# A change to a kernel

A Trainium2 kernel in raw Bass. Each change is traced through the code before it is run; then its result is given, and at the end why.

## The inputs

From the reference program:

~~~python
kernel_name = 'mk_prb_d1_jaxref_r8_b8db9f'
~~~

The reference program's inputs, by name, type and shape:

~~~text
L0_attn_x: float32 [4, 512, 256]
L0_attn_Wq: float32 [256, 256]
L0_attn_Wk: float32 [256, 16]
L0_attn_Wv: float32 [256, 16]
L0_attn_Wo: float32 [256, 256]
L0_attn_bo: float32 [256]
L0_ffn_router_w: float32 [256, 64]
L0_ffn_router_bias: float32 [64]
L0_ffn_wg: float32 [64, 256, 64]
L0_ffn_wu: float32 [64, 256, 64]
L0_ffn_wd: float32 [64, 64, 256]
L0_ffn_swg: float32 [2, 256, 256]
L0_ffn_swu: float32 [2, 256, 256]
L0_ffn_swd: float32 [2, 256, 256]
~~~

## The kernel

This version passes the check below. Parts that the changes do not touch are left out, as marked.

~~~python
import itertools
from contextlib import ExitStack
import numpy as np
import concourse.bass as bass
from concourse import mybir
B, L, D = 4, 512, 256
H, HD = 16, 16
ROT = HD // 4
WINDOW = 64
ROPE_BASE = 10000.0
MASKED = -1.0e9
E, F, TOPK = 64, 64, 4
S, HS = 2, 256
P = 128
NT = B * L // P
TPB = L // P
NC = D // P
QB = P // WINDOW
NBLK = NT * TOPK + E - 1
GS = 4
NGRP = -(-NBLK // GS)
NQK = (H + 1) * HD
NPROJ = NQK + HD + E
FC = S * HS // P
QPARTS = (0, 0, 0, 1, 1, 2)
KPARTS = (0, 1, 2, 0, 1, 0)
SROWS = len(QPARTS) * HD
MROWS = 2
QROWS = 16
EDGE = QROWS - 1
NQG = P // QROWS
NEAR = WINDOW + EDGE
KROWS = SROWS + MROWS + 2 * EDGE
GT = 4
WE = 2 * NC * F
EPS = 1e-5
LIFT = 2.0 ** 14
BEYOND, TAKEN = 3.0e38, -3.0e38
def layout_constants():
# ... lines 40 to 44 left out
    f32 = {
# ... lines 46 to 48 left out
        "ends": np.tile(P * np.arange(E), (P, 1)),
        "row": P * part[:, None],
    }
    b16 = {
# ... lines 53 to 55 left out
        "ramp": np.tile(np.arange(P), (P, 1)),
# ... lines 57 to 62 left out
    sees = np.tile(sees.reshape(2 * EDGE, 1, QROWS), (1, NQG * H, 1)).reshape(2 * EDGE, NQG * H * QROWS)
# ... lines 64 to 83 left out
SEMAPHORES = (
# ... lines 85 to 93 left out
def columns(t, widths):
    r, o = {}, 0
    for n, w in widths.items():
        r[n] = t[:, o:o + w]
        o += w
    return r
class Region:
    def __init__(self, t):
        self.t, self.o = t, 0
    def take(self, n, dt=mybir.dt.float32):
        wide = dt in (mybir.dt.float32, mybir.dt.int32, mybir.dt.uint32)
        words = n if wide else n // 2
        v = self.t[:, self.o:self.o + words]
        self.o += words
        assert self.o <= self.t.shape[1], (self.o, self.t.shape)
        return v if dt == mybir.dt.float32 else v.bitcast(dt)
def build(nc, x, Wq, Wk, Wv, Wo, bo, router_w, router_bias, wg, wu, wd, swg, swu, swd, c32, c16, edges, w32, w16, out):
    f32, bf16, f16 = mybir.dt.float32, mybir.dt.bfloat16, mybir.dt.float16
    i32, u32 = mybir.dt.int32, mybir.dt.uint32
    ALU, ACT, AX = mybir.AluOpType, mybir.ActivationFunctionType, mybir.AxisListType
    ctx = ExitStack()
    s = {n: ctx.enter_context(nc.semaphore("s_" + n)) for n in SEMAPHORES}
    def sb(name, shape, dt=f32):
        return ctx.enter_context(nc.sbuf_tensor(name, shape, dt))
    def in_steps(v, *dims):
        return bass.AP(v.tensor, v.offset, [list(v.ap[0])] + [list(d) for d in dims])
    psum = ctx.enter_context(nc.psum_tensor("bank", [P, 8 * 512], f32))
# ... lines 121 to 133 left out
    base_d = nc.dram_tensor("base_d", (NT, P, D), f32, kind="Internal").ap()
    xs_d = nc.dram_tensor("xs_d", (NT * P * TOPK, D), f32, kind="Internal").ap()
    y_d = nc.dram_tensor("y_d", (NBLK * P, D), f32, kind="Internal").ap()
# ... lines 137 to 151 left out
    EG = 8
    GW = EG * WE
# ... lines 154 to 159 left out
    VW = 2 * HD
# ... lines 161 to 165 left out
    krest = [ar.take(TPB * HD).rearrange("p (t d) -> p t d", d=HD) for _ in range(2)]
    wproj = ar.take(NC * NPROJ).rearrange("p (c n) -> p c n", c=NC)
    qrow = [ar.take(H * (SROWS + MROWS), bf16).rearrange("p (h n) -> p h n", h=H) for _ in range(2)]
    qtok = [r[:, :, 0:SROWS].rearrange("p h (c d) -> p h c d", d=HD) for r in qrow]
    rope = [ar.take(H * 2 * ROT).rearrange("p (h i d) -> p h i d", h=H, i=2) for _ in range(2)]
    rest = ar.take(H * HD).rearrange("p (h d) -> p h d", d=HD)
    SCORES_AT = ar.o // D
    NQ = 3
    qS = ar.take(NQ * H * P, bf16).rearrange("p (a u h q) -> p a u h q", a=NQ, u=NQG, h=H)
    kS = ar.take(2 * (WINDOW + P), bf16).rearrange("p (a n) -> p a n", a=2)
    v1 = ar.take(NT * VW).rearrange("p (t d) -> p t d", d=VW)
    probs = [ar.take(H * WINDOW) for _ in range(2)]
    oT = ar.take(4 * P).rearrange("p (g n) -> p g n", g=4)
    a_tok = ar.take(D)
    maxf = [ar.take(H) for _ in range(2)]
    negmax = [ar.take(MROWS * H, bf16).rearrange("p (m n) -> p m n", m=MROWS) for _ in range(2)]
    negmaxT = [ar.take(P, bf16) for _ in range(2)]
    rden = ar.take(H)
    last_negmaxT = ar.take(2 * P, bf16)
    wo_sb = ar.take(NC * D).rearrange("p (c d) -> p c d", c=NC)
    rt = Region(wdn)
    logit = rt.take(NT * E).rearrange("p (t e) -> p t e", e=E)
    biased = rt.take(NT * (E + TOPK)).rearrange("p (t e) -> p t e", e=E + TOPK)
    left_over = rt.take(NT * (E + TOPK)).rearrange("p (t e) -> p t e", e=E + TOPK)
    assert rt.o >= 3 * EG * P
    member = rt.take(NT * E, bf16).rearrange("p (t e) -> p t e", e=E)
    lifted = rt.take(NT * E).rearrange("p (t e) -> p t e", e=E)
    expo = rt.take(NT * E).rearrange("p (t e) -> p t e", e=E)
    pos8 = rt.take(NT * 8).rearrange("p (t k) -> p t k", k=8)
    gate8 = rt.take(NT * 8).rearrange("p (t k) -> p t k", k=8)
    expert, gate_of = [rt.take(NT * TOPK).rearrange("p (t k) -> p t k", k=TOPK) for _ in range(2)]
    kN = rt.take(3 * NQG * P, bf16).rearrange("p (a u n) -> p a u n", a=3, u=NQG)
    near_of = lambda T: 0 if T % TPB == 0 else 1 + (T - T // TPB - 1) % 2
    same = rt.take(NT * TOPK * TOPK).rearrange("p (t k i) -> p t k i", k=TOPK, i=TOPK)
    NX, NW = 8, 4
    rg = Region(spare)
    wcur = [rg.take(WE) for _ in range(NW)]
    used_up = Region(small)
    xrow = [rg.take(D) for _ in range(NX // 2)] + [used_up.take(D) for _ in range(NX // 2)]
    dcur = [used_up.take(P), rg.take(P)] + [cb[:, 2 * i * P:2 * (i + 1) * P].bitcast(f32) for i in range(2)]
    OTHER_DOWN = NT * TOPK // GS + 1
    bo_late = xrow[2]
    dcur_late = [x[:, h * P:(h + 1) * P] for x in xrow[0:2] for h in range(2)]
    down_weights_of = lambda G: dcur_late if G >= OTHER_DOWN and (G - OTHER_DOWN) % 2 == 0 else dcur
    sg = rg.take(GS * P)
    hT = [rg.take(GS * P) for _ in range(2)]
    yb = [rg.take(GS * D).rearrange("p (j d) -> p j d", d=D) for _ in range(2)]
    picks = kN[0:MROWS * NQG, near_of(NT - TPB)]
    PICKS_AT = NT - 2
    aTb = yb[1][:, 0, :].rearrange("p (c n) -> p c n", c=NC)
    ob = [yb[1][:, 1 + i, :] for i in range(2)]
    XB = NT * TOPK
    x_half = [xall[:, c * P:] for c in range(NC)]
    wall_v = wall[:, :].rearrange("p (e n) -> p e n", n=WE)
    wdn_v = wdn[:, :].rearrange("p (e d) -> p e d", d=P)
    GN = GT * P
    af = Region(xall)
    wsh = af.take(NC * 2 * S * HS).rearrange("p (c g n f) -> p c g n f", c=NC, g=2, n=S)
    wshd = af.take(FC * D).rearrange("p (k d) -> p k d", k=FC)
    LATE_AT = af.o // D + E - 1
    acc = af.take(NT * D).rearrange("p (t d) -> p t d", t=NT)
    ACC_AT = af.o // D + E - 1
    hs = [af.take(FC * GN).rearrange("p (k n) -> p k n", k=FC) for _ in range(2)]
    th, ah = [af.take(GN) for _ in range(2)], [af.take(GN) for _ in range(2)]
    yk = wall[:, 0:NT * TOPK * D].rearrange("p (t k d) -> p t k d", t=NT, k=TOPK)
    out_t = out.rearrange("b (t p) d -> (b t) p d", p=P)
    small_bank = bank[6]
    small16 = small_bank[:, :].bitcast(bf16)
    rows = lambda w: w.rearrange("(p c) n -> p c n", c=NC)
    PER_T = QB * 2
    LOADS = {"wproj": 3 * 16, "wsh": 2 * S * 16, "wo": 4 * 16, "w": 2 * NC * 16, "wdn": 2 * 16}
    XT = lambda T: (T + 1) * PER_T
    last_fill = 1 + 2 + 2
    NHID = NT // GT * FC
    def shared_units():
        for i in range(NHID):
            yield "hidden", i
            if FC <= i < NHID - 2:
                yield "project", i - FC
        for T in range(NHID - 2 - FC, NT):
            yield "project", T
    gate_bank = lambda i: bank[(0, 1, 3)[i % 3]]
    up_bank = lambda i: bank[(4, 2, 7)[i % 3]]
    shared_bank = lambda T: bank[5 + T % 2][:, 0:D]
    FETCH_FIRST = 4
    SUM_FIRST = (10, 11, 12)
    FIRST = 10
    ROUTE = ((1, 1, 1), (1, 0, 1))
    route_at = lambda T: ROUTE[T] if T < len(ROUTE) else (0, 0, 2 - T % 2 if T < 12 else 1)
    EXPERT_ROW, EXPONENTS, BIAS_AT = 13, 4, 18
    SCATTERED_AT = lambda T: 6 if T in (NT - 4, NT - 3) else 4
    NORM = ((0,), (1,), (2, 3))
    on_act = lambda T: T % TPB >= TPB // 2
    ready = lambda T: (s["normed_act" if on_act(T) else "normed"], T // TPB * (TPB // 2) + T % (TPB // 2) + 1)
    AHEAD = (2,)
    LATE_TILES = (((3,), (), (4, 5), (6,)), ((7,), (), (), (8,))) + tuple(((), (), (t,), ()) for t in range(9, NT))
    late_tile = lambda T, i: LATE_TILES[T][i] if T < len(LATE_TILES) else ()
    proj_bank = lambda T: bank[5 if T in (4, 6) else 7]
    KVR = P
    KV_AT = 2
    kvr_of = lambda T: psum[:, KV_AT * 512 + T * KVR:KV_AT * 512 + (T + 1) * KVR]
    kvr_of_tiles = lambda lo, hi: psum[:, KV_AT * 512 + lo * KVR:KV_AT * 512 + hi * KVR].rearrange("p (t n) -> p t n", n=KVR)
    BUSY = 18
    in_group = lambda G: range(G * GS, min((G + 1) * GS, NBLK))
    up_bank_of = lambda G: bank[1 + G % 2]
    y_banks = lambda G: ((bank[3], bank[5]), (bank[6], bank[7]))[G % 2]
    turn_bank = lambda b: bank[4 * (b % 2)]
    turned = lambda b: (s["gT_dve"] if b % 2 == 0 else s["gT_out"], b // 2 + 1)
    turns_of = lambda G: [[b for b in range(4 * G + 6 + 2 * k, 4 * G + 8 + 2 * k) if b < XB] for k in range(2)]
    stack_bank = lambda T: bank[4 if T else 7]
    def tensor(pe):
        small_reader = []
        wide_reader = []
        def wide_free():
            if wide_reader:
                sem, n = wide_reader[-1]
                pe.wait_ge(sem, n)
        def small_free():
            if small_reader:
                sem, n = small_reader[-1]
                pe.wait_ge(sem, n)
        def transpose_x(T):
            b, t = divmod(T, TPB)
            if T == 0:
                pe.wait_ge(s["c32"], 16)
            sem, n = ready(T)
            pe.wait_ge(sem, n)
            if T >= 2:
                pe.wait_ge(s["xT_out"], T - 1)
            pe.transpose(bank[T % 2][:, 0:P], x_n[b][:, t, 0::NC], ident)
            pe.transpose(bank[T % 2][:, P:2 * P], x_n[b][:, t, 1::NC], ident).then_inc(s["x_T"], 1)
        def keys_and_logits(T):
            if T == 0:
                pe.wait_ge(s["router"], 16)
                pe.wait_ge(s["wproj"], LOADS["wproj"])
            pe.wait_ge(s["xT_out"], T + 1)
            for c in range(NC):
                ins = pe.matmul(kvr_of(T)[:, 0:2 * HD + E], xnT[:, c, T * P:(T + 1) * P], wproj[:, c, H * HD:],
                                start=c == 0, stop=c == NC - 1)
            ins.then_inc(s["kvr"], 1)
        def kvr_read():
            pe.wait_ge(s["biased"], 2)
            pe.wait_ge(s["logit"], 2)
            pe.wait_ge(s["kv_out"], B)
        def busy():
            pe.wait_ge(s["fill"], 1)
            for _ in range(BUSY):
                pe.matmul(bank[4][0:SROWS, 0:5 * SROWS].rearrange("p (t n) -> p t n", n=SROWS), ktok[:, 0, 0:SROWS],
                          ktok[:, 0:5, 0:SROWS], start=True, stop=True)
        def project(T):
            if T == 4:
                kvr_read()
            if proj_bank(T) is bank[7]:
                wide_free()
                wide_reader.append((s["proj_q"], T + 1))
            elif T == 6:
                pe.wait_ge(s["proj_q"], 5)
            for c in range(NC):
                ins = pe.matmul(proj_bank(T)[:, 0:H * HD], xnT[:, c, T * P:(T + 1) * P], wproj[:, c, 0:H * HD],
                                start=c == 0, stop=c == NC - 1)
            ins.then_inc(s["proj"], 1)
        def stack(T, i):
            if T == 0 and i == 0:
                pe.wait_ge(s["c16"], 16)
                pe.wait_ge(s["fill"], 1 + 2)
            if i == 0:
                pe.wait_ge(s["q_left"], 2 * T + 2)
            if T == 0 and i == 0:
                wide_free()
                wide_reader.append((s["q_out"], 2))
            if T == 1 and i == 0:
                kvr_read()
            if T or i:
                pe.wait_ge(s["q_out"], 2 * T + i)
            o = stack_bank(T)[:, :].bitcast(bf16).rearrange("p (h n) -> p h n", n=P)
            for h in range(8):
                ins = pe.transpose(o[0:SROWS + MROWS, h, :], qrow[T % 2][:, 8 * i + h, :], identb)
            ins.then_inc(s["q_T"], 1)
        def stack_k(T):
            pe.wait_ge(s["k_split"], T // TPB + 1)
            small_free()
            pe.transpose(small16[0:SROWS + MROWS, 0:P], ktok[:, T, :], identb).then_inc(s["k_T"], 1)
            small_reader.append((s["k_out"], T + 1))
        def maxima(T, w):
            if w == 0:
                pe.wait_ge(s["k_near"], T + 1)
                pe.wait_ge(s["q_out"], 2 * T + 2)
            if T == 0 and w == 0:
                pe.wait_ge(s["edges"], 3 * 16)
            for e in range(2):
                n = PER_T * T + 2 * w + e
                if n >= 2:
                    pe.wait_ge(s["max"], n - 1)
                for i in range(4):
                    u, g = 4 * w + 2 * e + i // 2, i % 2
                    at = u % 4 * QROWS + 1
                    ins = pe.matmul(bank[e][:, i * NEAR:(i + 1) * NEAR],
                                    qS[0:KROWS, T % NQ, u, 8 * g:8 * g + 8, :].rearrange("p h q -> p (h q)"),
                                    kN[0:KROWS, near_of(T), u, at:at + NEAR], start=True, stop=True)
                ins.then_inc(s["by_query"], 1)
        def place(T):
            pe.wait_ge(s["mpart"], 2 * T + 2)
            small_free()
            maxima_of = negmax[T % 2].rearrange("p m n -> p (m n)")
            if T < NT - 1:
                pe.transpose(small16[0:MROWS * H, 0:P], maxima_of, identb).then_inc(s["max_T"], 1)
            else:
                for g in range(2):
                    ins = pe.transpose(small16[0:MROWS * NQG, g * P:(g + 1) * P], maxima_of[:, g::2], identb)
                ins.then_inc(s["max_T"], 1)
            small_reader.append((s["max_out"], T + 1))
        def scores(T, w, e):
            n = PER_T * T + 2 * w + e
            if w == 0 and e == 0:
                pe.wait_ge(s[f"placed{T % 2}"], (T // 2 + 1) * MROWS * 16)
            if n == 0:
                pe.wait_ge(s["rank_read"], 2)
            if n >= 2:
                pe.wait_ge(s["exp"], n - 1)
            for i in range(2):
                u = 4 * w + 2 * e + i
                ins = pe.matmul(bank[2 + e][:, i * 256:(i + 1) * 256], kN[0:KROWS, near_of(T), u, :],
                                qS[0:KROWS, T % NQ, u, :, :].rearrange("p h q -> p (h q)"), start=True, stop=True)
            ins.then_inc(s["by_key"], 1)
        def last_scores(w):
            T = NT - 1
            for e in range(2):
                pe.wait_ge(s["exp"], PER_T * T + 2 * w + e - 1)
                for i in range(2):
                    u = 4 * w + 2 * e + i
                    pe.matmul(bank[2 + e][:, i * 256:(i + 1) * 256], kN[0:KROWS, near_of(T), u, :],
                              qS[0:KROWS, T % NQ, u, :, :].rearrange("p h q -> p (h q)"), start=i == 0, stop=False,
                              skip_group_check=True)
# ... lines 399 to 408 left out
        def weigh(T, w):
            n = QB * T + w
            pe.wait_ge(s["exp"], 2 * n + 2)
            if w == 1:
                v = v0[:, T, :]
            else:
                v = v1[:, T, :]
                if T % TPB == 0:
                    pe.wait_ge(s[f"v1_{T // TPB}"], 32)
                if T:
                    pe.wait_ge(s["o_out"], T)
                else:
                    pe.wait_ge(s["proj_q"], 2 * TPB - 1)
                    pe.wait_ge(s["kv_out"], B)
            by_head = probs[n % 2].rearrange("p (u h q) -> p u h q", u=4, h=H)
            for j in range(4):
                ins = pe.matmul(bank[5][32 * j:32 * j + 32, w * 256:(w + 1) * 256], v,
                                by_head[:, :, 4 * j:4 * j + 4, :].rearrange("p u h q -> p u (h q)"), start=True, stop=True)
            ins.then_inc(s["weighted"], 1)
        def tokens(T):
            pe.wait_ge(s["o_out"], T + 1)
            small_free()
            for g in range(4):
                ins = pe.transpose(small_bank[:, g * P:(g + 1) * P], oT[:, g, :], ident)
            ins.then_inc(s["o_T"], 1)
            small_reader.append((s["a_tok"], T + 1))
        def attention(T):
            pe.wait_ge(s["a_tok"], T + 1)
            for c in range(NC):
                ins = pe.transpose(small_bank[:, c * P:(c + 1) * P], a_tok[:, c * P:(c + 1) * P], ident)
            ins.then_inc(s["a_T"], 1)
            small_reader.append((s["aT"], T + 1))
        def project_out(T):
            if T == 0:
                pe.wait_ge(s["wo"], LOADS["wo"])
            pe.wait_ge(s["aT"], T + 1)
            wide_free()
            for c in range(NC):
                ins = pe.matmul(bank[7][:, 0:D], aTb[:, c, :], wo_sb[:, c, :], start=c == 0, stop=c == NC - 1)
            ins.then_inc(s["attended"], 1)
            wide_reader.append((s["with_x"], T + 1))
        def totals():
            small_free()
            for i in range(2):
                pe.wait_ge(s["member"], i + 1)
                for t in range(8):
                    ins = pe.matmul(small_bank[:, i * E:(i + 1) * E], k16["ones"], member[:, 8 * i + t, :],
                                    start=t == 0, stop=t == 7)
            ins.then_inc(s["totals"], 1)
            small_reader.append((s["totals_read"], 1))
# ... lines 459 to 470 left out
        def expert_row():
            pe.wait_ge(s["diag"], 1)
            wide_free()
            pe.matmul(bank[7][:, 0:P], onesf, diag, start=True, stop=True).then_inc(s["expert_row"], 1)
            wide_reader.append((s["expert_read"], 1))
# ... lines 476 to 507 left out
                    ins.then_inc(s["projected"], 1)
        def turn(b):
            pe.wait_ge(s[f"xrow{b % NX}"], (b // NX + 1) * 16)
            if b >= 2:
                sem, n = turned(b - 2)
                pe.wait_ge(sem, n)
            elif b == 0:
                pe.wait_ge(s["max"], XT(NT - 1))
            else:
                pe.wait_ge(s["q_out"], 2 * NT)
            o = turn_bank(b)
            for c in range(NC):
                ins = pe.transpose(o[:, c * P:(c + 1) * P], xrow[b % NX][:, c::NC], ident)
            ins.then_inc(s["g_T"], 1)
        def turns(lo, hi):
            for b in range(lo, hi):
                turn(b)
        block_reg = [[ctx.enter_context(pe.register(f"block{n}_{i}")) for i in range(GS)] for n in range(2)]
        def find(G):
            if G == 0:
                pe.wait_ge(s["wslice"], 1)
            pe.load(block_reg[G % 2], wslice[0:1, 2, G * GS:(G + 1) * GS])
        def up(i):
            G, j = divmod(i, GS)
            if i == GS:
                pe.wait_ge(s["exp"], XT(NT - 1))
            if i < XB:
                sem, n = turned(i)
                pe.wait_ge(sem, n)
            pe.wait_ge(s["weights"], i + 1)
            o = pe.snap(block_reg[G % 2][j], min_val=0, max_val=(XB - 1) * D)
            for c in range(NC):
                ins = pe.matmul(up_bank_of(G)[:, j * P:(j + 1) * P], wcur[i % NW][:, c * 2 * F:(c + 1) * 2 * F],
                                x_half[c][:, bass.ds(o, P)], start=c == 0, stop=c == NC - 1)
            ins.then_inc(s["up"], 1)
        def ups(G):
            for i in in_group(G):
                up(i)
        def down(G):
            if G == 0:
                pe.wait_ge(s["o_out"], NT)
                pe.wait_ge(s["exp"], XT(NT - 1))
            if G == 1:
                pe.wait_ge(s["aT"], NT)
                pe.wait_ge(s["with_x"], NT)
            pe.wait_ge(s["h"], G + 1)
            pe.wait_ge(s["down_weights"], in_group(G).stop)
            if G >= 2:
                pe.wait_ge(s["y_out"], 2 * (G - 1))
            for i in in_group(G):
                j = i % GS
                for half, o in enumerate(y_banks(G)):
                    rows64 = slice(half * F, (half + 1) * F)
                    ins = pe.matmul(o[:, j * P:(j + 1) * P], hT[G % 2][rows64, j * P:(j + 1) * P],
                                    down_weights_of(G)[j][rows64, :],
                                    start=True, stop=True)
                    if i == in_group(G).stop - 1:
                        ins.then_inc(s["down"], 1)
        busy()
        for T in range(NT):
            transpose_x(T)
            if T >= 1:
                keys_and_logits(T - 1)
            if T in (2, 4):
                project(T // 2 - 1)
            if T == 12:
                stack(0, 0)
            if T == 13:
                stack_k(0)
            if T == 14:
                stack(0, 1)
        keys_and_logits(NT - 1)
        for t in AHEAD:
            project(t)
        stack_k(1)
        for T in range(NT):
            maxima(T, 0)
            for t in late_tile(T, 0):
                project(t)
            if T + 1 < NT:
                stack(T + 1, 0)
            for t in late_tile(T, 1):
                project(t)
            if T > 1:
                tokens(T - 2)
            maxima(T, 1)
            for t in late_tile(T, 2):
                project(t)
            if T == 0:
                totals()
                for i in range(2):
                    rank(i)
            if T:
                scores(T - 1, 0, 0)
                scores(T - 1, 0, 1)
            if T > 1:
                attention(T - 2)
            if T + 1 < NT:
                stack(T + 1, 1)
            if T:
                scores(T - 1, 1, 0)
                scores(T - 1, 1, 1)
            for t in late_tile(T, 3):
                project(t)
            place(T)
            if 0 < T < NT - 1:
                weigh(T - 1, 0)
                weigh(T - 1, 1)
            if T == EXPERT_ROW:
                expert_row()
            if T + 2 < NT:
                stack_k(T + 2)
            if 1 < T < NT - 1:
                project_out(T - 2)
        weigh(NT - 2, 0)
        last_scores(0)
        last_maxima(0)
        weigh(NT - 2, 1)
        project_out(NT - 3)
        turns(0, 2)
        last_scores(1)
        last_maxima(1)
        tokens(NT - 2)
        weigh(NT - 1, 0)
        turns(2, 4)
        weigh(NT - 1, 1)
        attention(NT - 2)
        turns(4, 6)
        project_out(NT - 2)
        tokens(NT - 1)
        find(0)
        up(0)
        up(1)
        turns(6, 8)
        up(2)
        up(3)
        find(1)
        attention(NT - 1)
        turns(8, FIRST)
        for G in range(1, NGRP + 1):
            if G == NGRP - 1:
                hidden(0, 0)
                down(G - 1)
            if G < NGRP:
                ups(G)
            if G < NGRP - 1:
                find(G + 1)
            if G == 1:
                project_out(NT - 1)
            for b in turns_of(G)[0]:
                turn(b)
            if G == NGRP:
                hidden(0, 1)
            if G != NGRP - 1:
                down(G - 1)
            for b in turns_of(G)[1]:
                turn(b)
        pe.wait_ge(s["with_x"], NT)
        shared()
    def scalar(act):
        act.dma_start(cf[:, :], c32).then_inc(s["c32"], 16)
        act.dma_start(wproj[:, :, NQK + HD:], rows(router_w)).then_inc(s["router"], 16)
        def root(n):
            ts = slice(NORM[n][0] * TPB, (NORM[n][-1] + 1) * TPB)
            act.wait_ge(s["var"], n + 1)
            act.activation(newt[:, ts], var[:, ts], ACT.Sqrt).then_inc(s["root"], 1)
        def normalize(T):
            b, t = divmod(T, TPB)
            n = min(b, 2)
            act.wait_ge(s["scaled"], 2 * n + 2)
            act.activation(x_n[b][:, t, :], x_in[b][:, t, :], ACT.Identity, bias=newt[:, T:T + 1],
                           scale=rstd[:, T:T + 1]).then_inc(s["normed_act"], 1)
        def copy_xT(T):
            act.wait_ge(s["x_T"], T + 1)
            act.activation(xnT[:, :, T * P:(T + 1) * P], bank[T % 2][:, 0:D].rearrange("p (c n) -> p c n", c=NC),
                           ACT.Copy).then_inc(s["xT_out"], 1)
        def copy_q(T):
            act.wait_ge(s["proj"], T + 1)
            act.activation(qkv[:, T, 0:H * HD], proj_bank(T)[:, 0:H * HD], ACT.Copy, scale=0.5).then_inc(s["proj_q"], 1)
        def copy_kv(b):
            ts = slice(b * TPB, (b + 1) * TPB)
            act.wait_ge(s["kvr"], ts.stop)
            act.activation(qkv[:, ts, H * HD:NQK + HD], kvr_of_tiles(ts.start, ts.stop)[:, :, 0:2 * HD], ACT.Copy,
                           scale=0.5).then_inc(s["kv_out"], 1)
        def copy_logits(i):
            act.wait_ge(s["biased"], i + 1)
            act.activation(logit[:, 8 * i:8 * i + 8, :], kvr_of_tiles(8 * i, 8 * i + 8)[:, :, 2 * HD:2 * HD + E],
                           ACT.Copy).then_inc(s["logit"], 1)
        def cast(T, part):
            q, qt = qk[:, T, 0:H, :], qtok[T % 2]
            n, first = QPARTS.count(part), QPARTS.index(part)
            if part == 0:
                if T >= 2:
                    act.wait_ge(s["q_T"], 2 * (T - 2) + 2)
                act.wait_ge(s["roped"], T + 1)
            else:
                act.wait_ge(s["q_left"], 2 * T + 1)
            source = q if part == 0 else rest
            act.activation(qt[:, :, first:first + n, :], source.unsqueeze(2).to_broadcast([P, H, n, HD]),
                           ACT.Copy).then_inc(s["q_part"], 1)
        def stack(T, i):
            act.wait_ge(s["q_T"], 2 * T + i + 1)
            if T >= NQ and i == 0:
                act.wait_ge(s["by_key"], XT(T - NQ))
            o = stack_bank(T)[:, :].bitcast(bf16).rearrange("p (h n) -> p h n", n=P)
            act.activation(qS[0:SROWS + MROWS, T % NQ, :, 8 * i:8 * i + 8, :].rearrange("p u h q -> p h u q"),
                           o[0:SROWS + MROWS].rearrange("p h (u q) -> p h u q", u=NQG), ACT.Copy).then_inc(s["q_out"], 1)
        def scores(T, w, e):
            n = QB * T + w
            if n >= 2 and e == 0:
                act.wait_ge(s["weighted"], n - 1)
            act.wait_ge(s["by_key"], 2 * n + e + 1)
            act.activation(probs[n % 2][:, e * 512:(e + 1) * 512], bank[2 + e][:, :], ACT.Exp).then_inc(s["exp"], 1)
        def attention(T):
            act.wait_ge(s["a_T"], T + 1)
            if T:
                act.wait_ge(s["attended"], T)
            act.activation(aTb, small_bank[:, 0:D].rearrange("p (c n) -> p c n", c=NC), ACT.Copy).then_inc(s["aT"], 1)
        def exponents():
            act.wait_ge(s["shifted"], 1)
            act.activation(expo, expo, ACT.Exp).then_inc(s["expo"], 1)
        def shared():
            for i in range(NHID):
                act.wait_ge(s["shared"], i + 1)
                if i >= 2:
                    act.wait_ge(s["ah"], i - 1)
                act.activation(th[i % 2], gate_bank(i), ACT.Tanh, scale=0.5).then_inc(s["th"], 1)
        def turn(b):
            if b == 1:
                act.wait_ge(s["q_left"], 2 * NT)
                act.wait_ge(s["weighted"], QB * (NT - 2))
            elif b == FIRST + 1:
                act.wait_ge(s["k_T"], NT)
                act.wait_ge(s["q_T"], 2 * NT)
                act.wait_ge(s["proj"], NT)
                act.wait_ge(s["weighted"], QB * NT)
            elif b in (SCORES_AT, SCORES_AT + 1):
                act.wait_ge(s["by_key"], XT(NT - 1))
                act.wait_ge(s["a_T"], NT)
                act.wait_ge(s["attended"], NT)
            act.wait_ge(s["g_T"], b + 1)
            act.activation(xall[:, b * D:(b + 1) * D], turn_bank(b)[:, 0:D], ACT.Copy).then_inc(s["gT_out"], 1)
        def silu(G):
            n = len(in_group(G)) * P
            act.wait_ge(s["up"], in_group(G).stop)
            if G:
                act.wait_ge(s["h"], G)
            act.activation(sg[0:F, 0:n], up_bank_of(G)[0:F, 0:n], ACT.Silu).then_inc(s["silu"], 1)
        def copy_y(G):
            n = len(in_group(G))
            act.wait_ge(s["down"], 2 * (G + 1))
            if G == 1:
                act.wait_ge(s["base_stored0"], NT // 2 * 16)
                act.wait_ge(s["base_stored1"], NT // 2 * 16)
            if G >= 2:
                act.wait_ge(s[f"y{G % 2}"], G // 2 * 16)
            for half, o in enumerate(y_banks(G)[0:2 if G < NGRP - 2 else 1]):
                act.activation(yb[G % 2][:, 0:n, half * P:(half + 1) * P], o[:, 0:n * P].rearrange("p (j d) -> p j d", d=P),
                               ACT.Copy).then_inc(s["y_out"], 1)
        act.wait_ge(s["v_fill"], 3)
        act.activation(unread[:, :], v1[:, 0, 0:1], ACT.Sqrt)
        root(0)
        normalize(2)
        normalize(3)
        for T in range(NT):
            if T in (5, 9, 13):
                copy_kv(T // TPB - 1)
            if T in (3, 5):
                copy_q(T // 2 - 1)
            copy_xT(T)
            if T == 2:
                root(1)
            if T == 3:
                normalize(6)
                normalize(7)
            if T == 7:
                root(2)
                normalize(10)
                normalize(11)
            if T in (9, 10):
                normalize(T + 5)
            if T == 5:
                cast(0, 0)
            if T == 8:
                cast(0, 1)
            if T == 12:
                cast(1, 0)
            if T == 13:
                stack(0, 0)
            if T == 14:
                cast(1, 1)
            if T == 15:
                stack(0, 1)
        copy_kv(B - 1)
        copy_logits(0)
        copy_q(AHEAD[0])
        copy_logits(1)
        for T in range(NT):
            for t in late_tile(T, 0):
                copy_q(t)
            if T + 2 < NT:
                cast(T + 2, 0)
            if T + 1 < NT:
                stack(T + 1, 0)
            for t in late_tile(T, 1):
                copy_q(t)
            if T + 2 < NT:
                cast(T + 2, 1)
            for t in late_tile(T, 2):
                copy_q(t)
            if T:
                scores(T - 1, 0, 0)
            if T > 1:
                attention(T - 2)
            if T:
                scores(T - 1, 0, 1)
                scores(T - 1, 1, 0)
                scores(T - 1, 1, 1)
            for t in late_tile(T, 3):
                copy_q(t)
            if T + 1 < NT:
                stack(T + 1, 1)
            if T == 0:
                act.wait_ge(s["c32"], 16)
                act.activation(unread[:, :], ident[:, 0:1], ACT.Exp)
            if T == EXPONENTS:
                exponents()
        scores(NT - 1, 0, 0)
        scores(NT - 1, 0, 1)
        turn(1)
        scores(NT - 1, 1, 0)
        scores(NT - 1, 1, 1)
        turn(3)
        attention(NT - 2)
        turn(5)
        act.activation(unread[:, :], ident[:, 0:1], ACT.Silu)
        turn(7)
        silu(0)
        attention(NT - 1)
        turn(9)
        for G in range(1, NGRP + 1):
            if G == NGRP - 1:
                copy_y(G - 1)
            if G < NGRP:
                silu(G)
            for b in turns_of(G)[0][1:]:
                turn(b)
            if G != NGRP - 1:
                copy_y(G - 1)
            for b in turns_of(G)[1][1:]:
                turn(b)
            if G == NGRP - 1:
                act.activation(unread[:, :], ident[:, 0:1], ACT.Tanh)
        shared()
    def vector(dve):
        rs_n = [0]
        def rs(ins):
            rs_n[0] += 1
            ins.then_inc(s["rs"], 1)
            dve.wait_ge(s["rs"], rs_n[0])
        def statistics(b, tiles):
            dve.wait_ge(s[f"x{b}"], 16)
            for t in tiles:
                dve.bn_stats(stats[:, b % 2 * TPB + t, :], x_in[b][:, t, :]).then_inc(s["stats"], 1)
        def moments(b):
            for t in range(TPB):
                dve.wait_ge(s["stats"], b * TPB + t + 1)
                dve.bn_aggr(mv[:, b * TPB + t, :], stats[:, b % 2 * TPB + t, :]).then_inc(s["moments"], 1)
        def variance(n):
            ts = slice(NORM[n][0] * TPB, (NORM[n][-1] + 1) * TPB)
            dve.wait_ge(s["moments"], ts.stop)
            dve.tensor_scalar(var[:, ts], mv[:, ts, 1], EPS, None, ALU.add).then_inc(s["var"], 1)
        def scale(n):
            ts = slice(NORM[n][0] * TPB, (NORM[n][-1] + 1) * TPB)
            dve.wait_ge(s["root"], n + 1)
            rs(dve.reciprocal(rstd[:, ts], newt[:, ts]))
            rs(dve.tensor_tensor(newt[:, ts], rstd[:, ts], rstd[:, ts], ALU.mult))
            rs(dve.tensor_tensor(newt[:, ts], newt[:, ts], var[:, ts], ALU.mult))
            rs(dve.tensor_scalar(newt[:, ts], newt[:, ts], -0.5, 1.5, ALU.mult, ALU.add))
            dve.tensor_tensor(rstd[:, ts], rstd[:, ts], newt[:, ts], ALU.mult).then_inc(s["scaled"], 1)
            dve.wait_ge(s["scaled"], 2 * n + 1)
            dve.scalar_tensor_tensor(newt[:, ts], mv[:, ts, 0], -1.0, rstd[:, ts], ALU.mult, ALU.mult).then_inc(s["scaled"], 1)
        def normalize(b, n):
            dve.wait_ge(s["scaled"], 2 * n + 1)
            for t in range(TPB // 2):
                T = b * TPB + t
                dve.tensor_scalar(x_n[b][:, t, :], x_in[b][:, t, :], mv[:, T, 0:1], rstd[:, T:T + 1],
                                  ALU.subtract, ALU.mult).then_inc(s["normed"], 1)
        def stack(T):
            dve.wait_ge(s["k_T"], T + 1)
            if T == 0:
                dve.wait_ge(s["fill"], last_fill)
            else:
                dve.wait_ge(s["k_near"], T)
            dve.tensor_copy(kS[0:SROWS + MROWS, T % 2, WINDOW:], small16[0:SROWS + MROWS, 0:P])
            dve.tensor_copy(kS[0:SROWS + MROWS, (T + 1) % 2, 0:WINDOW],
                            small16[0:SROWS + MROWS, P - WINDOW:P]).then_inc(s["k_out"], 1)
        def near(T):
            there = [t for t in range(T) if near_of(t) == near_of(T)]
            if there:
                dve.wait_ge(s["by_key"], XT(there[-1]))
            dve.wait_ge(s["k_out"], T + 1)
            to, of = kN[0:SROWS + MROWS, near_of(T)], kS[0:SROWS + MROWS, T % 2, :]
            n = WINDOW // QROWS
            dve.tensor_copy(in_steps(to, (n * P, QB), (P + QROWS, n), (1, NEAR + 1)),
                            in_steps(of, (WINDOW, QB), (QROWS, n), (1, NEAR + 1))).then_inc(s["k_near"], 1)
        def leave(T, part):
            q, qt = qk[:, T, 0:H, :], qtok[T % 2]
            dve.wait_ge(s["q_part"], 2 * T + part + 1)
            if part:
                dve.wait_ge(s["q_left"], 2 * T + 1)
            dve.tensor_tensor(qt[:, :, QPARTS.index(2), :] if part else rest, rest if part else q,
                              qt[:, :, QPARTS.index(part), :], ALU.subtract).then_inc(s["q_left"], 1)
        def maxima(T, w):
            for e in range(2):
                dve.wait_ge(s["by_query"], PER_T * T + 2 * w + e + 1)
                dve.tensor_reduce(maxf[T % 2][:, w * 8 + 4 * e:w * 8 + 4 * e + 4],
                                  bank[e][:, 0:4 * NEAR].rearrange("p (g n) -> p g n", g=4), AX.X, ALU.max,
                                  negate=True).then_inc(s["max"], 1)
        def split(T):
            m, f = negmax[T % 2], maxf[T % 2]
            dve.wait_ge(s["max"], XT(T))
            if T >= 2:
                dve.wait_ge(s["max_T"], T - 1)
            dve.tensor_copy(m[:, 0, :], f).then_inc(s["mpart"], 1)
            dve.wait_ge(s["mpart"], 2 * T + 1)
            dve.tensor_tensor(m[:, 1, :], f, m[:, 0, :], ALU.subtract).then_inc(s["mpart"], 1)
        def place(T):
            dve.wait_ge(s["max_T"], T + 1)
            if T >= 2:
                dve.wait_ge(s[f"placed{T % 2}"], T // 2 * MROWS * 16)
            if T < NT - 1:
                dve.tensor_copy(negmaxT[T % 2][0:MROWS * H, :], small16[0:MROWS * H, 0:P]).then_inc(s["max_out"], 1)
            else:
                dve.tensor_copy(last_negmaxT[0:MROWS * NQG, :], small16[0:MROWS * NQG, 0:2 * P]).then_inc(s["max_out"], 1)
        def output(T):
            dve.wait_ge(s["weighted"], QB * T + 2)
            if T:
                dve.wait_ge(s["o_T"], T)
            dve.tensor_copy(oT.rearrange("p g (a q) -> p a g q", q=QROWS),
                            bank[5][:, :].rearrange("p (a g q) -> p a g q", g=4, q=QROWS)).then_inc(s["o_out"], 1)
        def tokens(T):
            o = small_bank[:, :].rearrange("p (j c) -> p j c", c=2 * HD)
            dve.wait_ge(s["o_T"], T + 1)
            if T:
                dve.wait_ge(s["a_T"], T)
            dve.reciprocal(rden.unsqueeze(2), o[:, :, HD:HD + 1]).then_inc(s["rden"], 1)
            dve.wait_ge(s["rden"], T + 1)
            dve.tensor_tensor(a_tok.rearrange("p (j c) -> p j c", c=HD), o[:, :, 0:HD],
                              rden.unsqueeze(2).to_broadcast([P, H, HD]), ALU.mult).then_inc(s["a_tok"], 1)
        def add_x(T):
            b, t = divmod(T, TPB)
            dve.wait_ge(s["attended"], T + 1)
            if T >= 2:
                dve.wait_ge(s[f"base_stored{T % 2}"], T // 2 * 16)
            dve.tensor_tensor(ob[T % 2], bank[7][:, 0:D], x_in[b][:, t, :], ALU.add).then_inc(s["with_x"], 1)
# ... lines 964 to 979 left out
        def chain(ins):
            route_n[0] += 1
            ins.then_inc(s["route"], 1)
            dve.wait_ge(s["route"], route_n[0])
# ... lines 984 to 1081 left out
            dve.tensor_copy(erow, bank[7][:, 0:P]).then_inc(s["expert_read"], 1)
            dve.wait_ge(s["expert_read"], 1)
            chain(dve.tensor_scalar(wslice[0:1, 0, :], erow[0:1, :], float(WE), None, ALU.mult))
            yield
            chain(dve.tensor_scalar(wslice[0:1, 1, :], erow[0:1, :], float(P), None, ALU.mult))
            chain(dve.scalar_tensor_tensor(diag[0:1, :], erow[0:1, :], -1.0, k16["ramp"][0:1, :], ALU.mult, ALU.add))
            chain(dve.tensor_scalar(diag[0:1, :], diag[0:1, :], float(NT * TOPK - 1), None, ALU.min))
            dve.tensor_scalar(wslice[0:1, 2, :], diag[0:1, :], float(D), None, ALU.mult).then_inc(s["wslice"], 1)
        def hidden(G):
            n = len(in_group(G)) * P
            dve.wait_ge(s["silu"], G + 1)
            if G >= 2:
                dve.wait_ge(s["down"], 2 * (G - 1))
            for half in (slice(0, F), slice(F, P)):
                ins = dve.tensor_tensor(hT[G % 2][half, 0:n], up_bank_of(G)[F:P, 0:n], sg[0:F, 0:n], ALU.mult)
            ins.then_inc(s["h"], 1)
        def copy_last_y(G):
            n = len(in_group(G))
            dve.wait_ge(s["down"], 2 * (G + 1))
            dve.wait_ge(s[f"y{G % 2}"], G // 2 * 16)
            dve.tensor_copy(yb[G % 2][:, 0:n, P:2 * P], y_banks(G)[1][:, 0:n * P].rearrange("p (j d) -> p j d", d=P)).then_inc(s["y_out_dve"], 1)
        def shared_hidden(i):
            g, k = divmod(i, FC)
            dve.wait_ge(s["th"], i + 1)
            if i >= 2:
                dve.wait_ge(s["hs"], i - 1)
            dve.scalar_tensor_tensor(ah[i % 2], th[i % 2], 1.0, gate_bank(i), ALU.add, ALU.mult).then_inc(s["ah"], 1)
            dve.wait_ge(s["ah"], i + 1)
            if k == 0 and g >= 2:
                dve.wait_ge(s["projected"], (g - 1) * GT)
            dve.scalar_tensor_tensor(hs[g % 2][:, k, :], ah[i % 2], 0.5, up_bank(i), ALU.mult, ALU.mult).then_inc(s["hs"], 1)
        def add_bias(b):
            dve.wait_ge(s["bo"], 16)
            dve.wait_ge(s[f"acc{b}"], 16)
            a = acc[:, b * TPB:(b + 1) * TPB, :]
            dve.tensor_tensor(a, a, bo_late.unsqueeze(1).to_broadcast([P, TPB, D]), ALU.add).then_inc(s["with_bo"], 1)
        def add_shared(T):
            dve.wait_ge(s["with_bo"], T // TPB + 1)
            if T in SUM_FIRST:
                dve.wait_ge(s["sum"], TOPK * (T + 1))
            dve.wait_ge(s["projected"], T + 1)
            dve.tensor_tensor(acc[:, T, :], acc[:, T, :], shared_bank(T), ALU.add).then_inc(s["based"], 1)
        def sum_up(T):
            a = acc[:, T, :]
            if T in SUM_FIRST:
                dve.wait_ge(s["with_bo"], T // TPB + 1)
            else:
                dve.wait_ge(s["based"], T + 1)
            if T < NT - 1:
                dve.wait_ge(s[f"fetched{T}"], TOPK * 16)
            for k in range(TOPK):
                if T == NT - 1:
                    dve.wait_ge(s[f"last_fetched{k}"], 16)
                if k:
                    dve.wait_ge(s["sum"], TOPK * T + k)
                dve.scalar_tensor_tensor(a, yk[:, T, k, :], gate[:, T, k:k + 1], a, ALU.mult,
                                         ALU.add).then_inc(s["sum"], 1)
        every = range(TPB)
        statistics(0, every)
        moments(0)
        variance(0)
        statistics(1, every[:1])
        scale(0)
        normalize(0, 0)
        statistics(1, every[1:])
        moments(1)
        variance(1)
        statistics(2, every[:1])
        scale(1)
        normalize(1, 1)
        statistics(2, every[1:])
        moments(2)
        statistics(3, every)
        moments(3)
        variance(2)
        scale(2)
        normalize(2, 2)
        normalize(3, 2)
        leave(0, 0)
        leave(0, 1)
        route = routing()
        next(route)
        leave(1, 0)
        next(route)
        stack(0)
        near(0)
        leave(1, 1)
        next(route)
        for T in range(NT):
            steps = route_at(T)
            if T + 1 < NT:
                stack(T + 1)
            maxima(T, 0)
            if T + 2 < NT:
                leave(T + 2, 0)
            if T > 2:
                add_x(T - 3)
            if T > 1:
                tokens(T - 2)
            for _ in range(steps[0]):
                next(route, None)
            maxima(T, 1)
            split(T)
            for _ in range(steps[1]):
                next(route, None)
            if T + 2 < NT:
                leave(T + 2, 1)
            place(T)
            for _ in range(steps[2]):
                next(route, None)
            if T + 1 < NT:
                near(T + 1)
            if T:
                output(T - 1)
        turn(0)
        add_x(NT - 3)
        tokens(NT - 2)
        turn(2)
        output(NT - 1)
        turn(4)
        add_x(NT - 2)
        tokens(NT - 1)
        turn(6)
        hidden(0)
        turn(8)
        for G in range(1, NGRP + 1):
            if G == 1:
                add_x(NT - 1)
            for b in turns_of(G)[0][:1]:
                turn(b)
            if G == NGRP - 1:
                copy_last_y(G - 1)
            if G < NGRP:
                hidden(G)
            for b in turns_of(G)[1][:1]:
                turn(b)
            if NGRP - B <= G < NGRP:
                add_bias(G - (NGRP - B))
        copy_last_y(NGRP - 1)
        for i in range(NHID - 2):
            shared_hidden(i)
            if i >= FC:
                add_shared(i - FC)
                sum_up(i - FC)
        shared_hidden(NHID - 2)
        sum_up(10)
        shared_hidden(NHID - 1)
        sum_up(11)
        add_shared(10)
        add_shared(11)
        sum_up(12)
        add_shared(12)
        add_shared(13)
        sum_up(13)
        add_shared(14)
        add_shared(15)
        sum_up(14)
        sum_up(15)
    def gpsimd(pool):
        pool.memset(v0[:, :, HD:], 0.5).then_inc(s["v_fill"], 1)
        pool.memset(v1[:, :, :], 0.5).then_inc(s["v_fill"], 1)
        pool.wait_ge(s["v_fill"], 2)
        pool.memset(v1[0:WINDOW, :, 0:HD], 0.0).then_inc(s["v_fill"], 1)
        pool.memset(ktok[:, :, :], 1.0).then_inc(s["fill"], 1)
        for r in qrow:
            pool.memset(r[:, :, SROWS:], 0.0).then_inc(s["fill"], 1)
        pool.memset(kS[:, :, :], 0.0).then_inc(s["fill"], 1)
        pool.memset(kN[0:SROWS + MROWS], 0.0).then_inc(s["fill"], 1)
        pool.wait_ge(s["fill"], last_fill)
        prep_n = [0]
        def prep(ins):
            prep_n[0] += 1
            ins.then_inc(s["prep"], 1)
            pool.wait_ge(s["prep"], prep_n[0])
        def prepare_k(b):
            ts = slice(b * TPB, (b + 1) * TPB)
            pool.wait_ge(s["kv_out"], b + 1)
            k = qk[:, ts, H, :]
            x1, x2 = k[:, :, 0:ROT], k[:, :, ROT:2 * ROT]
            cs = k32["cos"].rearrange("p (t d) -> p t d", d=ROT)
            sn = k32["sin"].rearrange("p (t d) -> p t d", d=ROT)
            pool.tensor_tensor(krope[0], x1, cs, ALU.mult)
            pool.tensor_tensor(krope[1], x2, sn, ALU.mult)
            pool.tensor_tensor(krope[2], x1, sn, ALU.mult)
            prep(pool.tensor_tensor(krope[3], x2, cs, ALU.mult))
            pool.tensor_tensor(x1, krope[0], krope[1], ALU.subtract)
            prep(pool.tensor_tensor(x2, krope[2], krope[3], ALU.add))
            parts = ktok[:, ts, 0:SROWS].rearrange("p t (i d) -> p t i d", d=HD)
            twice = lambda v: v.unsqueeze(2).to_broadcast([P, TPB, 2, HD])
            pool.tensor_copy(parts[:, :, 0:4:3, :], twice(k))
            prep(pool.tensor_copy(parts[:, :, 5, :], k))
            prep(pool.tensor_tensor(krest[0], k, parts[:, :, 5, :], ALU.subtract))
            prep(pool.tensor_copy(parts[:, :, 1:5:3, :], twice(krest[0])))
            prep(pool.tensor_tensor(krest[1], krest[0], parts[:, :, 1, :], ALU.subtract))
            pool.tensor_copy(parts[:, :, 2, :], krest[1]).then_inc(s["k_split"], 1)
        def rotate(T):
            t = T % TPB
            pool.wait_ge(s["proj_q"], T + 1)
            q = qk[:, T, 0:H, :]
            x12 = q[:, :, 0:2 * ROT].rearrange("p h (i d) -> p h i d", i=2)
            over = lambda v: v[:, t * ROT:(t + 1) * ROT].unsqueeze(1).unsqueeze(1).to_broadcast([P, H, 2, ROT])
            if T:
                pool.wait_ge(s["roped"], T)
            pool.tensor_tensor(rope[0], x12, over(k32["cos"]), ALU.mult)
# ... lines 1286 to 1304 left out
        def find_expert(G):
            pool.load(expert_reg[G % 2], wslice[0:1, 0, G * GS:(G + 1) * GS])
        def find_down(G):
            pool.load(down_reg[G % 2], wslice[0:1, 1, G * GS:(G + 1) * GS])
# ... lines 1309 to 1341 left out
        def rotate_whole(T):
            for _ in rotate(T):
                pass
# ... lines 1345 to 1353 left out
        for T in range(NT):
# ... lines 1355 to 1377 left out
        def fetch(T, k, of):
            pool.indirect_dma_start(out=yk[:, T, k, :], out_offset=None, in_=of,
                                    in_offset=bass.IndirectOffsetOnAxis(ap=y_row[:, T, k:k + 1], axis=0)
                                    ).then_inc(s[f"fetched{T}" if T < NT - 1 else f"last_fetched{k}"], 16)
        pool.wait_ge(s["y0"], NGRP // 2 * 16)
        for T in range(FETCH_FIRST):
            fetch(T, TOPK - 1, y_d[0:(NGRP - 1) * GS * P])
        pool.wait_ge(s["y1"], NGRP // 2 * 16)
        for T in range(NT):
# ... lines 1387 to 1390 left out
    def sync(sp):
        def load_x(b):
            sp.dma_start(x_in[b], x_b[b]).then_inc(s[f"x{b}"], 16)
        def load_experts(groups):
            for i in groups:
                for half in range(2):
                    es = slice(i * EG + half * EG // 2, i * EG + (half + 1) * EG // 2)
                    for g, w in enumerate((wg, wu)):
                        sp.dma_start(wall_v[:, es, g * NC * F:(g + 1) * NC * F],
                                     w[es].rearrange("e (p c) f -> p e (c f)", c=NC)).then_inc(s[f"w{i}"], 16)
                        yield
# ... lines 1402 to 1426 left out
        def load_v1(b):
            ts = slice(b * TPB, (b + 1) * TPB)
            sp.wait_ge(s["kv_out"], b + 1)
            sp.dma_start(v1[WINDOW:P, ts, 0:HD], v0[0:WINDOW, ts, 0:HD]).then_inc(s[f"v1_{b}"], 16)
            sp.dma_start(v1[0:WINDOW, b * TPB + 1:(b + 1) * TPB, 0:HD],
                         v0[WINDOW:P, b * TPB:(b + 1) * TPB - 1, 0:HD]).then_inc(s[f"v1_{b}"], 16)
        def load_down(groups):
            for j in groups:
                es = slice(j * EG, (j + 1) * EG)
                if j == E // EG - 2:
                    sp.wait_ge(s["by_key"], XT(NT - 1))
                for h in range(2):
                    sp.dma_start(wdn_v[h * F:(h + 1) * F, es],
                                 wd[es, :, h * P:(h + 1) * P].rearrange("e f d -> f e d")).then_inc(s[f"wdn{j}"], 16)
                    yield
        def place(T):
            sp.wait_ge(s["max_out"], T + 1)
            if T >= NQ:
                sp.wait_ge(s["by_key"], XT(T - NQ))
            for i in range(MROWS):
                dst = qS[SROWS + i:SROWS + i + 1, T % NQ, :, :, :].rearrange("o u (g h) q -> o (u g) (h q)", g=2)
                sp.dma_start(dst, negmaxT[T % 2][i * H:(i + 1) * H, :]).then_inc(s[f"placed{T % 2}"], 16)
        def store_base(T):
            sp.wait_ge(s["with_x"], T + 1)
            sp.dma_start(base_d[T], ob[T % 2]).then_inc(s[f"base_stored{T % 2}"], 16)
        def load_block(b):
            if b == 0:
                sp.wait_ge(s["scattered"], NT * TOPK * 16)
                sp.wait_ge(s["gate"], 1)
            if b == NX // 2:
                sp.wait_ge(s["wslice"], 1)
            if b >= NX:
                sp.wait_ge(s["g_T"], b - NX + 1)
            sp.dma_start(xrow[b % NX], xs_d[b * P:(b + 1) * P, :]).then_inc(s[f"xrow{b % NX}"], 16)
        def load_blocks(lo, hi):
            for b in range(lo, hi):
                load_block(b)
# ... lines 1464 to 1468 left out
        DOWN_AT, NEXT_DOWN_AT = 7, 12
        for T in range(NT):
# ... lines 1471 to 1518 left out
        def load_late():
            sp.wait_ge(s["up"], LATE_AT)
            for g, w in enumerate((swg, swu)):
                for n in range(S):
                    sp.dma_start(wsh[:, :, g, n, :], rows(w[n])).then_inc(s["wsh"], 16)
                    yield
            sp.dma_start(wshd, swd.rearrange("s (k p) d -> p (s k) d", p=P)).then_inc(s["wshd"], 16)
            yield
        def load_base():
            sp.wait_ge(s["up"], ACC_AT)
            for b in range(B):
                ts = slice(b * TPB, (b + 1) * TPB)
                sp.dma_start(acc[:, ts, :], base_d[ts].rearrange("t p d -> p t d")).then_inc(s[f"acc{b}"], 16)
                yield
# ... lines 1533 to 1553 left out
        for T in range(NT):
# ... lines 1555 to 1564 left out
_INS = ["x", "Wq", "Wk", "Wv", "Wo", "bo", "router_w", "router_bias", "wg", "wu", "wd", "swg", "swu", "swd"]
def kernel(**inputs):
# ... lines 1567 to 1573 left out
    args = [nc.dram_tensor(n, a.shape, mybir.dt.from_np(a.dtype), kind="ExternalInput").ap() for n, a in arrays.items()]
    out = nc.dram_tensor("out_0", (B, L, D), mybir.dt.float32, kind="ExternalOutput").ap()
# ... lines 1576 to 1579 left out
~~~

## The check

Each version is built for the chip and then run in the instruction-level simulator with its race detector on. The run must end, and the outputs must be finite and agree with the reference within bounds. A version can fail by a data race, a semaphore race, a deadlock, NaN or inf, wrong values, a read of memory that it has not written, or a refusal by the build. The simulator fills memory that was never written with NaN and refuses most reads of bytes that still belong to an earlier tile.

## Change 1, to the kernel above

~~~diff
--- before.py
+++ after.py
@@ -600,10 +600,10 @@
             if T:
                 scores(T - 1, 0, 0)
                 scores(T - 1, 0, 1)
+            if T + 1 < NT:
+                stack(T + 1, 1)
             if T > 1:
                 attention(T - 2)
-            if T + 1 < NT:
-                stack(T + 1, 1)
             if T:
                 scores(T - 1, 1, 0)
                 scores(T - 1, 1, 1)
@@ -612,11 +612,12 @@
             place(T)
             if 0 < T < NT - 1:
                 weigh(T - 1, 0)
+            if T + 2 < NT:
+                stack_k(T + 2)
+            if 0 < T < NT - 1:
                 weigh(T - 1, 1)
             if T == EXPERT_ROW:
                 expert_row()
-            if T + 2 < NT:
-                stack_k(T + 2)
             if 1 < T < NT - 1:
                 project_out(T - 2)
         weigh(NT - 2, 0)
@@ -817,10 +818,10 @@
                 copy_q(t)
             if T:
                 scores(T - 1, 0, 0)
+                scores(T - 1, 0, 1)
             if T > 1:
                 attention(T - 2)
             if T:
-                scores(T - 1, 0, 1)
                 scores(T - 1, 1, 0)
                 scores(T - 1, 1, 1)
             for t in late_tile(T, 3):
@@ -1174,8 +1175,6 @@
             maxima(T, 0)
             if T + 2 < NT:
                 leave(T + 2, 0)
-            if T > 2:
-                add_x(T - 3)
             if T > 1:
                 tokens(T - 2)
             for _ in range(steps[0]):
@@ -1187,6 +1186,8 @@
             if T + 2 < NT:
                 leave(T + 2, 1)
             place(T)
+            if T > 2:
+                add_x(T - 3)
             for _ in range(steps[2]):
                 next(route, None)
             if T + 1 < NT:
~~~

### Trace

1. The hunks in diff order.
- `tensor`, first hunk: `stack(T + 1, 1)` moves ahead of `attention(T - 2)`. It touches bank 4, `qrow`, `q_T`, `q_out`; attention touches bank 6, `a_T`, `a_tok`.
- `tensor`, second hunk: `stack_k(T + 2)` moves between `weigh(T - 1, 0)` and `weigh(T - 1, 1)`, and ahead of `expert_row()`. It touches bank 6, `small_reader`, `k_T`.
- `scalar`: `scores(T - 1, 0, 1)` moves ahead of `attention(T - 2)`. It touches bank 3, `probs`, `exp`.
- `vector`, two hunks: `add_x(T - 3)` moves from before `tokens(T - 2)` to after `place(T)`. It touches bank 7, `ob`, `attended`, `with_x`, `base_stored`.

2. TensorE `stack(T + 1, 1)` earlier. For T=2 it is `stack(3, 1)`, with `pe.wait_ge(s["q_out"], 2 * T + i)` = 7. The seventh increment is ScalarE's `stack(3, 0)`, issued in ScalarE's trip 2 before `scores(1, 0, 0)`. That copy needs `q_T` ≥ 7 from TensorE's `stack(3, 0)`, earlier in the same trip. Does it depend on the attention now behind it? ScalarE reaches `attention(0)` only after that copy, so no cycle arises. At T=15 the guard `T + 1 < NT` drops the call. Banks 4 and 6 are disjoint.

3. TensorE `stack_k` earlier. The preceding bank 6 user is `place(T)`, which appends `(s["max_out"], T + 1)`. `stack_k` then calls `small_free()`, so it waits for that copy wherever it sits among the weighs. For T=2, `stack_k(4)` waits `max_out` ≥ 3. VectorE's `place(2)` supplies it after `max_T` ≥ 3, which TensorE has already issued. Neither `weigh` nor `expert_row` touches bank 6 or `small_reader`: weigh writes bank 5, and expert_row writes bank 7. The order of list entries stays place, then stack_k, then the next tokens. This closes by `small_free()`.

4. ScalarE `scores(T - 1, 0, 1)` earlier. It waits `by_key` ≥ 2n + 2. TensorE issues `scores(T - 1, 0, 1)` before `attention(T - 2)`, so that increment does not rest on `aT`. At T=2, n=2, the wait is 6, reached before TensorE's attention. `probs[0]` reuse is guarded by the `weighted` wait at e == 0, which still comes first. Nothing fails here.

5. VectorE `add_x` later. Who waits for `with_x` on TensorE, and before which point? `project_out(T)` ends in `wide_reader.append((s["with_x"], T + 1))`, and every later bank 7 user calls `wide_free()`. Those users include `project(t)` when `proj_bank(T) is bank[7]`, which is every tile but 4 and 6.

6. `LATE_TILES` by hand: entry 0 is `((3,), (), (4, 5), (6,))`, entry 1 is `((7,), (), (), (8,))`, entry 2 has tile 9 in slot 2, entry 3 tile 10 in slot 2, and so on to entry 8 with tile 15.
TensorE trip 2: slot 2 runs `project(9)`, appending `(proj_q, 10)`. At its end `project_out(0)` runs, since 1 < 2 < 15, and appends `(with_x, 1)`.
TensorE trip 3: `maxima(3, 0)`, `stack(4, 0)`, `tokens(1)`, `maxima(3, 1)`, then `project(10)`. Its `wide_free()` waits `with_x` ≥ 1. `place(3)` comes later in this trip.

7. Where does the first `with_x` increment come from now? `add_x(0)` runs in VectorE trip 3 (`if T > 2`). The order there is `maxima(3, 0)`, `leave(5, 0)`, `tokens(1)`, `maxima(3, 1)`, `split(3)`, `leave(5, 1)`, `place(3)`, `add_x(0)`.
`place(3)` begins `dve.wait_ge(s["max_T"], T + 1)`, that is `max_T` ≥ 4. `max_T` rises once per TensorE `place`, and the fourth is TensorE's `place(3)`, behind the blocked `project(10)`.

8. Could another increment break the ring? `with_x` is incremented in the printed code only by `add_x`; `max_T` only by TensorE `place`. The hidden `rank` runs in trip 0, before the entry appended in trip 2, so it cannot replace that last `wide_reader` entry. The hidden `last_maxima` is called only after the loop. The semaphore waits in TensorE's own stream precede `project(10)`'s matmuls, and `place(3)` follows in program order, so the wait holds everything behind it. In the old order `add_x(0)` preceded `maxima(3, 1)` on VectorE and needed only `attended` ≥ 1, from `project_out(0)` in trip 2, so no ring existed.

9. Remaining place: `ob[T % 2]` reuse still waits `base_stored` when T ≥ 2, and the bank 7 read stays guarded by `attended`; no race is added by the delay.

10. Weighing: the other moves close. The ring TensorE `project(10)` → `with_x` 1 → VectorE `add_x(0)` behind `place(3)` → `max_T` 4 → TensorE `place(3)` behind `project(10)` holds on every schedule. The forecast is a deadlock in trip 3, before any wrong value can appear.

Verdict before the run: it deadlocks (chance of passing: 2 in 100).

### Result

The version deadlocked.

~~~text
DeadlockException: Deadlock detected!
simulate(): machine quiescent with 14 timeline(s) still parked — deadlock:
  Core 0: PE waits for DVE, DVE waits for PE.
  Core 0: PE is stuck at I-955 (Matmult, kernel.py:324): s_with_x (Sem222) is 0 and must be >= 1. DVE I-6020 (TensorTensor, kernel.py:964) would add 1, but comes 2 instructions after I-6017, where DVE is stuck; 15 more instructions would add to it.
  Core 0: DVE is stuck at I-6017 (EventSemaphore, just before kernel.py:941): s_max_T (Sem161) is 3 and must be >= 4. PE I-984 (Matmult, kernel.py:371) would add 1, but comes 22 instructions after I-955, where PE is stuck; 12 more instructions would add to it.
  Core 0: ACT is stuck at I-5015 (Activation, kernel.py:687): s_proj (Sem157) is 10 and must be >= 11. PE I-956 (Matmult, kernel.py:324) would add 1, but comes 1 instruction after I-955, where PE is stuck; 5 more instructions would add to it.
  Core 0: SP is stuck at I-99 (DMACopy, kernel.py:1452): s_with_x (Sem222) is 0 and must be >= 1. DVE I-6020 (TensorTensor, kernel.py:964) would add 1, but comes 2 instructions after I-6017, where DVE is stuck; 15 more instructions would add to it.
  Core 0: PL is stuck at I-7286 (RegisterMove, just before kernel.py:1301): s_by_key (Sem162) is 8 and must be >= 11. PE I-960 (Matmult, kernel.py:387) would add 1, but comes 4 instructions after I-955, where PE 
~~~

## Trying a fix

Steps 6 to 8 found this ring. PE I-955 is `project(10)` wanting `s_with_x` 1; DVE I-6017 is `place(3)` wanting `s_max_T` 4, ahead of `add_x(0)`, I-6020. ACT and SP wait downstream; Pool's line is cut. `add_x` must precede `place`; behind `leave` suffices.

~~~diff
--- before.py
+++ after.py
@@ -1186,7 +1186,7 @@
             if T + 2 < NT:
                 leave(T + 2, 1)
-            place(T)
             if T > 2:
                 add_x(T - 3)
+            place(T)
             for _ in range(steps[2]):
                 next(route, None)
~~~

`add_x(T - 3)` now needs only `attended`, given by `project_out(T - 3)` one trip earlier, and the earlier base stores. The VectorE waits before it need `maxima(T, 1)` and the query casts, which precede the late projection. `with_x` therefore frees bank 7 before `place(T)` is needed. All other moves stay. The main risk is a left-out Pool or SP wait that ties `leave(T + 2, 1)` to later TensorE work; in trip 3 that leave had already completed. Chance of passing: 90 in 100.

The patched version passed the check.

The run confirms that the order between `leave(T + 2, 1)` and `place(T)` passes in the simulator; the patched version was not run on a chip. The patch cures the fault and gives up only the last stage of the delay. "`add_x` must precede `place`" is too strong as a rule for every trip: this ring needs a late projection into bank 7 ahead of TensorE's `place(T)`, which only trips 3 to 8 have among those that run `add_x`. The kept moves passed together, not each alone.

## Why change 1 failed

Each engine executes its waits in program order, as the message shows by counting instructions from the stuck one to the one that would add. An increment that stands behind a blocked wait cannot serve another engine on which that wait depends. Before the change, `add_x(T - 3)` stood ahead of `tokens(T - 2)`. Its own waits rested only on work from earlier trips, and the VectorE waits in front of it in its trip, those of `stack(T + 1)`, `maxima(T, 0)` and `leave(T + 2, 0)`, did not need the late projection.

A chip would hang too: the waits are unsatisfiable in the program, which the Trainium skill's page on debugging hangs lists as a cause of kernel hangs.

The trace in hindsight. The forecast of the deadlock was right. Steps 6 to 8 decided it and hold. The other numbers recounted also hold: `q_out` 7 for `stack(3, 1)`, `max_out` 3 for `stack_k(4)`, `by_key` 6 for n=2.

Step 5 is too wide where it says that every later bank 7 user calls `wide_free()`: `down` writes bank 7 for odd G without that call, behind its own `pe.wait_ge(s["with_x"], NT)` at G == 1. The ring does not rest on it, since `project(10)` does call `wide_free()`.

Step 8 names the hidden `rank` and `last_maxima` and rests only on where they are called. The patched version keeps the moves of `stack`, `stack_k` and ScalarE's `scores`; its pass agrees with steps 2 to 4 in the simulator. The trace named no second fault, and the run showed none.

To carry over. When a step that frees a PSUM bank or another buffer moves later on one engine past a wait on another, find the next user of that bank or buffer and check that the increment which the wait needs does not stand behind that user, in its engine's order or through the waits of further engines.
